# A change to a kernel

A Trainium2 kernel in Tile for eight cores. Each change is traced through the code before it is run; then its result is given, and at the end why.

## The inputs

From the reference program:

~~~python
kernel_name = 'mk_adj_resnorm_d2_adj_r2_4a912c'
~~~

The reference program's inputs, by name, type and shape, before any split over the cores:

~~~text
x: bfloat16 [5120, 64]
adj: bfloat16 [5120, 5120]
L0_gnn_W_u: bfloat16 [64, 64]
L0_gnn_diag_u: bfloat16 [2048]
L0_gnn_par_u: bfloat16 [2]
L0_gnn_W_i: bfloat16 [64, 64]
L0_gnn_diag_i: bfloat16 [3072]
L0_gnn_par_i: bfloat16 [2]
L0_gnn_ln_gamma: bfloat16 [64]
L0_gnn_ln_beta: bfloat16 [64]
L1_gnn_t: bfloat16 [1]
L1_gnn_B: bfloat16 [64, 64]
L1_gnn_W1: bfloat16 [65, 128]
L1_gnn_b1: bfloat16 [128]
L1_gnn_W2: bfloat16 [128, 64]
L1_gnn_b2: bfloat16 [64]
~~~

## The kernel

This version passes the check below.

~~~python
import concourse.bass as bass
import concourse.tile as tile
from concourse import mybir
from concourse.masks import make_identity
BF = mybir.dt.bfloat16
F32 = mybir.dt.float32
ALU = mybir.AluOpType
ACT = mybir.ActivationFunctionType
AX = mybir.AxisListType
N = 5120
D = 64
NC = 8
R = N // NC
P = 128
K = R // P
T = N // P
NU = 2048
TU = NU // P
E1 = D + 1
WARM = (5, 1, 0, 1, 2)
LEAD = 8
CHUNKS = (3,) + (2,) * 18 + (1,)
Q = T // NC
WARM_IN = (1, 1, 1, 1, 2)
FR = 4
def input_shard_spec():
    return {
        "adj": (("core_a", "core_b", "hbm"), None),
        "x": (("core_a", "core_b", "hbm"), None),
    }
ORDER = """
lt2 lo2 lt3 lo3 w0 lt4 lo4 w1 lt5 lo5 w2 lt6 lo6 w3 lt7 lo7 w4 z.0 z.8 zo0 zsend0 z.9 z.10 z.11 lt8 lo8 z.12
lt9 lo9 z.13 lt10 lo10 z.14 lt11 lo11 z.15 lt12 lo12 zo1 zsend1 z.16 lt13 lo13 z.17 lt14 lo14 z.18 lt15 lo15
z.19 lt16 lo16 z.20 lt17 lo17 z.21 lt18 lo18 z.22 lt19 lo19 z.23 lt20 lo20 zo2 zsend2 zr0 zg0 z.24 lt21 lo21
z.25 lt22 lo22 z.26 lt23 lo23 z.27 lt24 lo24 zr1 zg1 z.28 lt25 lo25 z.29 lt26 lo26 z.30 lt27 lo27 z.31 lt28
lo28 zo3 zsend3 z.32 lt29 lo29 z.33 lt30 lo30 z.34 lt31 lo31 z.35 lt32 lo32 zr2 zg2 z.36 lt33 lo33 z.37 lt34
lo34 z.38 lt35 lo35 z.39 lt36 lo36 lt38 zo4 lt37 lt39 lo38 zsend4 lo37 zr3 h00 h20 zr4 h10 zg3 h01 lo39 h11
zg4 h02 bt h03 bto h12 h04 hbias h13 sq0 hbo h14 r10 tg0 h21 tg1 h22 y0 sq1 h23 b0 r11 h24 a0 y1 h30 r20 sq2
b1 h31 n0 r12 h32 tg2 a1 f0 y2 h33 r21 fo0 h34 b2 n1 p0 h40 a2 sq3 po0 f1 h41 r13 bsend0 tg3 r22 h42 fo1 y3
h43 n2 p1 b3 h44 po1 a3 f2 s01 sq4 fo2 bsend1 r14 s00 tg4 r23 p2 s03 y4 hid0 n3 s04 b4 po2 s14 a4 bsend2 r24
s10 tanh f3 n4 s11 fo3 s02 lift p3 f4 s12 po3 fo4 s24 bsend3 th0 s20 drop1 p4 drop0 hid3 s22 po4 drop3 th3 in1
in0 in2 bsend4 s21 drop4 rsq drop2 s34 io0 s31 s30 gb1 gb2 in4 s41 gb0 in3 s44 b31 s40 io3 a31 s32 r31 b30 s42
n31 gb3 gb4 s13 a30 b32 xsend1 r30 s23 b34 a32 s33 a34 n30 r32 s43 r34 xsend0 n32 n34 xsend2 b33 xsend4 a33
r33 n33 xsend3
"""
ON_ACT = """
lo3 lo5 lo8 lo10 lo13 lo15 lo18 lo20 lo23 lo25 lo28 lo30 lo33 lo35 fo1 po1 lo37 lo38 zo0 zo1 zo2 zo3 zo4
""".split()
STORES = (1, 0, 4, 2, 3)
def kernel(tc, ins, outs):
    nc = tc.nc
    out = outs[0]
    x, adj = ins["x"], ins["adj"]
    groups = [list(range(NC))]
    q = tc.keep_in_program_order
    def bc(v, n):
        return v.unsqueeze(1).broadcast_to([P, n, D])
    with (
        tc.sbuf_pool(name="big", bufs=1) as big,
        tc.sbuf_pool(name="cst", bufs=1) as cst,
        tc.sbuf_pool(name="wk", bufs=1) as wk,
        tc.psum_pool(name="ps", bufs=1) as ps,
    ):
        bank = [ps.tile([P, 512], F32, name=f"bank{i}") for i in range(8)]
        dgr = cst.tile([T, P], BF, name="dgr")
        q(nc.gpsimd.dma_start(out=dgr[TU:T, :], in_=ins["L0_gnn_diag_i"][:].rearrange("(t p) -> t p", p=P)))
        q(nc.gpsimd.dma_start(out=dgr[0:TU, :], in_=ins["L0_gnn_diag_u"][:].rearrange("(t p) -> t p", p=P)))
        ident = cst.tile([P, P], BF, name="ident")
        make_identity(nc, ident[:])
        xx = cst.tile([P, K, 2, D], BF, name="xx")
        xo = xx[:, :, 0, :]
        w_sb = cst.tile([P, D], BF, name="w_sb")
        par = cst.tile([P, 2, 2], BF, name="par")
        a_sb = big.tile([P, K, N], BF, name="a_sb")
        vecs = cst.tile([P, 3, D], BF, name="vecs")
        b_sb = cst.tile([P, P], BF, name="b_sb")
        w1 = cst.tile([P, P], BF, name="w1")
        w1b = cst.tile([2, P], BF, name="w1b")
        tb = cst.tile([2, 1], BF, name="tb")
        w2 = cst.tile([P, D], BF, name="w2")
        a_view = adj[:, :].rearrange("(k p) c -> p k c", p=P)
        def load_a(i):
            lo, hi = sum(CHUNKS[:i]) * P, sum(CHUNKS[:i + 1]) * P
            q(nc.sync.dma_start(out=a_sb[:, :, lo:hi], in_=a_view[:, :, lo:hi]))
        q(nc.sync.dma_start(out=xo, in_=x[:, :].rearrange("(k p) f -> p k f", p=P)))
        load_a(0)
        q(nc.sync.dma_start(out=w_sb[0:D, :], in_=ins["L0_gnn_W_u"][:, :]))
        q(nc.sync.dma_start(out=w_sb[D:P, :], in_=ins["L0_gnn_W_i"][:, :]))
        for j, nm in enumerate(("L0_gnn_par_u", "L0_gnn_par_i")):
            q(nc.sync.dma_start(out=par[:, j, :], in_=ins[nm][:].unsqueeze(0).broadcast_to([P, 2])))
        small = [(vecs[:, j, :], ins[nm][:].unsqueeze(0).broadcast_to([P, D])) for j, nm in
                 enumerate(("L0_gnn_ln_gamma", "L0_gnn_ln_beta", "L1_gnn_b2"))]
        small += [(b_sb[0:D, 0:D], ins["L1_gnn_B"][:, :]), (w1[0:D, :], ins["L1_gnn_W1"][0:D, :]), (w2[:], ins["L1_gnn_W2"][:, :])]
        nc.scalar.preload_act_table(ACT.Abs_reciprocal_sqrt)
        zero = cst.tile([P, 512], BF, name="zero")
        q(nc.vector.memset(zero[:], 0.0))
        q(nc.vector.memset(b_sb[:], 0.0))
        q(nc.vector.memset(w1[:], 0.0))
        q(nc.vector.memset(tb[:], 1.0))
        side = cst.tile([P, T], F32, name="side")
        q(nc.vector.memset(side[:], 0.0))
        q(nc.vector.memset(side[0:D, 0:TU], 1.0))
        q(nc.vector.memset(side[D:P, TU:T], 1.0))
        cpar = cst.tile([P, T], F32, name="cpar")
        q(nc.vector.memset(cpar[:], 1.0))
        eps = cst.tile([P, 1], F32, name="eps")
        q(nc.vector.memset(eps[:], 1e-5))
        e_own = cst.tile([P, K, D], BF, name="e_own")
        at = big.tile([P, T, K, P], BF, name="at")
        zp_sb = [cst.tile([P, NC, D], BF, name=f"zp_sb{i}") for i in range(Q)]
        zr = [cst.tile([P, NC, D], BF, name=f"zr{i}") for i in range(Q)]
        zs = [cst.tile([P, D], BF, name=f"zs{i}") for i in range(Q)]
        zf = [cst.tile([P, NC, E1], BF, name=f"zf{i}") for i in range(Q)]
        for f in zf:
            q(nc.vector.memset(f[:, :, D:E1], 1.0))
        bT = cst.tile([P, D], BF, name="bT")
        x1 = cst.tile([P, K, P], BF, name="x1")
        q(nc.vector.memset(x1[:], 0.0))
        hb = cst.tile([P, 1], F32, name="hb")
        pid_v = nc.vector.partition_id()
        for i in range(1, len(CHUNKS)):
            load_a(i)
            if i >= 9 and small:
                dst, src = small.pop(0)
                q(nc.sync.dma_start(out=dst, in_=src))
        if True:
            zp = [bank[3 - i % 2][:].rearrange("p (r f) -> p r f", f=D) for i in range(Q)]
            pts = [b[:, 0:R // 2].bitcast(BF).rearrange("p (c r) -> p c r", r=P) for b in bank]
            def transpose_tile(t):
                pt = pts[4 + t % 4]
                for k in range(K):
                    q(nc.tensor.transpose(pt[:, k, :], a_sb[:, k, t * P:(t + 1) * P], ident[:]))
            def transpose_out(t, vector):
                pt = pts[4 + t % 4]
                if vector:
                    q(nc.vector.tensor_copy(at[:, t, :, :], pt))
                else:
                    q(nc.scalar.copy(at[:, t, :, :], pt))
            def z_tile(t):
                for k in range(K):
                    q(nc.tensor.matmul(zp[t // NC][:, t % NC, :], lhsT=a_sb[:, k, t * P:(t + 1) * P], rhs=e_own[:, k, :],
                                       start=(k == 0), stop=(k == K - 1)))
            def z_out(i):
                if f"zo{i}" in ON_ACT:
                    q(nc.scalar.copy(zp_sb[i][:], zp[i]))
                else:
                    q(nc.vector.tensor_copy(zp_sb[i][:], zp[i]))
            pw, pd = bank[0], bank[1]
            idle = pd[:]
            def warm(n):
                for _ in range(n):
                    q(nc.tensor.matmul(idle, lhsT=zero[:, 0:P], rhs=zero[:], start=True, stop=True))
            warm(WARM[0])
            psx = bank[2][:].bitcast(BF)
            xT = cst.tile([P, K, P], BF, name="xT")
            q(nc.vector.tensor_copy(xx[:, :, 1, :], xo))
            for k in range(K):
                q(nc.tensor.transpose(psx[:, k * P:(k + 1) * P], xx[:, k, :, :].rearrange("p j f -> p (j f)"), ident[:]))
            xs = cst.tile([P, K], F32, name="xs")
            q(nc.vector.tensor_reduce(xs[:], xo, axis=AX.X, op=ALU.add))
            xc = cst.tile([P, K, D], F32, name="xc")
            q(nc.vector.scalar_tensor_tensor(xc[:], xs[:].unsqueeze(2).broadcast_to([P, K, D]), -1.0 / D, xo,
                                             op0=ALU.mult, op1=ALU.add))
            q(nc.vector.tensor_tensor(xT[:], psx[:, 0:R].rearrange("f (k p) -> f k p", p=P),
                                      side[:, bass.ds(pid_v * K, K)].unsqueeze(2).broadcast_to([P, K, P]), op=ALU.mult))
            ws = cst.tile([P, 1], F32, name="ws")
            q(nc.vector.tensor_reduce(ws[:], w_sb[:], axis=AX.X, op=ALU.add))
            wc = cst.tile([P, D], BF, name="wc")
            q(nc.vector.scalar_tensor_tensor(wc[:], ws[:].broadcast_to([P, D]), -1.0 / D, w_sb[:], op0=ALU.mult, op1=ALU.add))
            parf = cst.tile([P, 2, 2], F32, name="parf")
            q(nc.gpsimd.tensor_copy(parf[:], par[:]))
            for j, (lo, hi) in enumerate(((0, TU), (TU, T))):
                q(nc.gpsimd.tensor_scalar(cpar[:, lo:hi], cpar[:, lo:hi], parf[:, j, 0:1], parf[:, j, 1:2], op0=ALU.mult, op1=ALU.mult))
            warm(WARM[1])
            for t in (0, 1):
                transpose_tile(t)
                transpose_out(t, False)
            psd = psx[:, R:R + T]
            q(nc.tensor.transpose(psd, dgr[:, :], ident[0:T, 0:T]))
            warm(WARM[2])
            for k in range(K):
                q(nc.tensor.matmul(pw[:, k * D:(k + 1) * D], lhsT=xT[:, k, :], rhs=wc[:], start=True, stop=True))
            dgc = cst.tile([P, K], F32, name="dgc")
            q(nc.vector.tensor_tensor(dgc[:], psd[:, bass.ds(pid_v * K, K)], cpar[:, bass.ds(pid_v * K, K)], op=ALU.mult))
            for k in range(K):
                q(nc.vector.scalar_tensor_tensor(e_own[:, k, :], pw[:, k * D:(k + 1) * D], dgc[:, k:k + 1], xc[:, k, :],
                                                 op0=ALU.mult, op1=ALU.add))
            q(nc.gpsimd.dma_start(out=w1b[0:1, :], in_=ins["L1_gnn_W1"][D:D + 1, :]))
            q(nc.gpsimd.dma_start(out=w1b[1:2, :], in_=ins["L1_gnn_b1"][:].unsqueeze(0)))
            q(nc.gpsimd.dma_start(out=tb[0:1, :], in_=ins["L1_gnn_t"][:].unsqueeze(0)))
            res2 = wk.tile([P, K, D], F32, name="res2")
            gam = wk.tile([P, E1], F32, name="gam")
            q(nc.gpsimd.memset(gam[:, D:E1], 1.0))
            q(nc.gpsimd.tensor_copy(gam[:, 0:D], vecs[:, 0, :]))
            q(nc.gpsimd.tensor_tensor(res2[:], xo, bc(vecs[:, 1, :], K), op=ALU.add))
            q(nc.gpsimd.tensor_tensor(res2[:], res2[:], xo, op=ALU.add))
        xg = [wk.tile([P, NC, D], BF, name=f"xg{k}") for k in range(K)]
        fin = [wk.tile([P // FR, NC, FR * D], BF, name=f"fin{k}") for k in range(K)]
        x1T = wk.tile([P, K, P], BF, name="x1T")
        xb = wk.tile([P, K, D], BF, name="xb")
        hg = wk.tile([P, K, E1], F32, name="hg")
        y = wk.tile([P, K, D], F32, name="y")
        st = wk.tile([P, K, 6], F32, name="st")
        mv = wk.tile([P, 3, K, 2], F32, name="mv")
        rs = wk.tile([P, 3, K], F32, name="rs")
        sq = wk.tile([P, K, D], F32, name="sq")
        base = wk.tile([P, K, D], BF, name="base")
        x1p = wk.tile([P, K, D], F32, name="x1p")
        nb = wk.tile([P, K, D], F32, name="nb")
        hT = wk.tile([P, K, P], BF, name="hT")
        x2 = wk.tile([P, K, D], BF, name="x2")
        cc = None
        if True:
            hb_ = [bank[i] for i in (0, 1, 2, 4, 3)]
            hs = [b[:, 0:E1] for b in hb_]
            gs = [b[:, 0:D] for b in hb_]
            def copy(name, dst, src):
                if name in ON_ACT:
                    q(nc.scalar.copy(dst, src))
                else:
                    q(nc.vector.tensor_copy(dst, src))
            def z_send(i):
                inc = cc.remote_dma_broadcast_einops(zr[i][:], zp_sb[i][:], remote_sem=cc.sems[i],
                                                     rearrange="R P S F -> S P R F")
                cc.wait_inc(cc.sems[i], inc, acquire=[zr[i][:]])
            def z_sum(i):
                with nc.allow_low_precision("A^T e is stored as bf16"):
                    q(nc.vector.tensor_reduce(zs[i][:], zr[i][:].rearrange("p r f -> p f r"), axis=AX.X, op=ALU.add))
            def z_gather(i):
                inc = cc.remote_dma_broadcast_einops(zf[i][:, :, 0:D], zs[i][:], remote_sem=cc.sems[Q + i],
                                                     repeat="R p f -> S p R f")
                cc.wait_inc(cc.sems[Q + i], inc, acquire=[zf[i][:, :, 0:D]])
            def h_part(k, i):
                for r in range(NC):
                    q(nc.tensor.matmul(hs[k], lhsT=at[:, i * NC + r, k, :], rhs=zf[i][:, r, :],
                                       start=(i == 0 and r == 0), stop=(i == Q - 1 and r == NC - 1)))
            def square(k):
                q(nc.scalar.activation(sq[:, k, :], hs[k][:, 0:D], ACT.Square, accum_out=mv[:, 0, k, 0:1]))
            def times_gamma(k):
                q(nc.vector.tensor_tensor(hg[:, k, :], hs[k], gam[:], op=ALU.mult))
            def rstd(j, k, var, scale):
                q(nc.scalar.activation(rs[:, j, k:k + 1], var, ACT.Abs_reciprocal_sqrt, bias=eps[:], scale=scale))
            def residual(k):
                q(nc.vector.scalar_tensor_tensor(y[:, k, :], hg[:, k, 0:D], rs[:, 0, k:k + 1], res2[:, k, :],
                                                 op0=ALU.mult, op1=ALU.add))
            def bn(k, src):
                q(nc.vector.bn_stats(out=st[:, k, :], in_=src))
            def bn2(j, k):
                q(nc.vector.bn_aggr(out=mv[:, j, k, :], in_=st[:, k, :]))
            def norm2(k):
                q(nc.vector.tensor_scalar(x1[:, k, 0:D], y[:, k, :], mv[:, 1, k, 0:1], rs[:, 1, k:k + 1],
                                          op0=ALU.subtract, op1=ALU.mult))
            flips = [bank[7][:, (k % 2) * D:(k % 2 + 1) * D].bitcast(BF) for k in range(K)]
            def flip_b():
                q(nc.tensor.transpose(bank[7][:, 3 * D:4 * D].bitcast(BF), b_sb[:], ident[:]))
            def flip_b_out():
                q(nc.vector.tensor_copy(bT[:], bank[7][:, 3 * D:4 * D].bitcast(BF)[:, 0:D]))
            def flip(k):
                q(nc.tensor.transpose(flips[k], x1[:, k, :], ident[:]))
            def flip_out(k):
                copy(f"fo{k}", x1T[:, k, :], flips[k])
            xm = [bank[6][:, k * D:(k + 1) * D] for k in range(K)]
            def proj(k):
                q(nc.tensor.matmul(xm[k], lhsT=x1T[:, k, :], rhs=bT[:], start=True, stop=True))
            def proj_out(k):
                copy(f"po{k}", xb[:, k, :], xm[k])
            def xb_send(k):
                inc = cc.remote_dma_broadcast_einops(xg[k][:], xb[:, k, :], remote_sem=cc.sems[k], repeat="R p f -> S p R f")
                cc.wait_inc(cc.sems[k], inc, acquire=[xg[k][:]])
            def spread(c, k):
                last = order.index(f"s{c}{k}") > order.index(f"gb{k}")
                for r in range(NC):
                    q(nc.tensor.matmul(gs[k], lhsT=at[:, r * K + c, k, :], rhs=xg[c][:, r, :],
                                       start=(c == 0 and r == 0), stop=(last and c == K - 1 and r == NC - 1)))
            def spread_base(k):
                last = order.index(f"gb{k}") > order.index(f"s{K - 1}{k}")
                q(nc.tensor.matmul(gs[k], lhsT=ident[:], rhs=base[:, k, :], start=False, stop=last))
            def z_first():
                for t in range(LEAD):
                    z_tile(t)
            hid = {0: bank[5][:, 0:3 * P], 3: bank[7][:, 2 * P:4 * P]}
            def hidden(lo, hi):
                q(nc.tensor.matmul(hid[lo], lhsT=w1[:], rhs=x1T[:, lo:hi, :].rearrange("f k p -> f (k p)"),
                                   start=True, stop=True))
            def hidden_out(lo, hi):
                q(nc.scalar.activation(hT[:, lo:hi, :].rearrange("h k p -> h (k p)"), hid[lo], ACT.Tanh, bias=hb[:]))
            def hidden_bias():
                q(nc.tensor.matmul(bank[7][:, 2 * D:2 * D + 1], lhsT=w1b[:], rhs=tb[:], start=True, stop=True))
            def hidden_bias_out():
                q(nc.vector.tensor_copy(hb[:], bank[7][:, 2 * D:2 * D + 1]))
            def table(f):
                q(nc.scalar.preload_act_table(f))
            pu = bank[5][:, 0:K * D]
            def lift():
                q(nc.gpsimd.tensor_tensor(x1p[:], x1[:, :, 0:D], bc(vecs[:, 2, :], K), op=ALU.add))
            def drop(k):
                q(nc.vector.scalar_tensor_tensor(nb[:, k, :], xb[:, k, :], hg[:, k, D:E1], x1p[:, k, :],
                                                 op0=ALU.mult, op1=ALU.subtract))
            def intra(k):
                q(nc.tensor.matmul(pu[:, k * D:(k + 1) * D], lhsT=hT[:, k, :], rhs=w2[:], start=True, stop=True))
            def intra_out(lo, hi):
                q(nc.vector.tensor_tensor(base[:, lo:hi, :].rearrange("p k f -> p (k f)"), pu[:, lo * D:hi * D],
                                          nb[:, lo:hi, :].rearrange("p k f -> p (k f)"), op=ALU.subtract))
            def norm3(k):
                q(nc.vector.tensor_scalar(x2[:, k, :], gs[k], mv[:, 2, k, 0:1], rs[:, 2, k:k + 1],
                                          op0=ALU.subtract, op1=ALU.mult))
            def x_send(k):
                inc = cc.remote_dma_broadcast_einops(fin[k][:], x2[:, k, :], remote_sem=cc.sems[K + k],
                                                     repeat="R (p i) f -> S p R (i f)", sizes={"i": FR})
                cc.wait_inc(cc.sems[K + k], inc, acquire=[fin[k][:]])
            steps = {"lift": (lift,), "bt": (flip_b,), "bto": (flip_b_out,), "hbias": (hidden_bias,), "hbo": (hidden_bias_out,), "tanh": (table, ACT.Tanh), "hid0": (hidden, 0, 3),
                     "hid3": (hidden, 3, 5), "th0": (hidden_out, 0, 3), "th3": (hidden_out, 3, 5),
                     "rsq": (table, ACT.Abs_reciprocal_sqrt), "io0": (intra_out, 0, 3), "io3": (intra_out, 3, 5)}
            for k in range(K):
                steps.update({
                    f"zsend{k}": (z_send, k), f"zr{k}": (z_sum, k), f"zg{k}": (z_gather, k), f"bsend{k}": (xb_send, k),
                    f"sq{k}": (square, k), f"tg{k}": (times_gamma, k),
                    f"r1{k}": (rstd, 0, k, mv[:, 0, k, 0:1], 1.0 / D), f"y{k}": (residual, k), f"b{k}": (bn, k, y[:, k, :]),
                    f"a{k}": (bn2, 1, k), f"r2{k}": (rstd, 1, k, mv[:, 1, k, 1:2], 1.0), f"n{k}": (norm2, k),
                    f"f{k}": (flip, k), f"fo{k}": (flip_out, k), f"p{k}": (proj, k), f"po{k}": (proj_out, k),
                    f"drop{k}": (drop, k), f"in{k}": (intra, k),
                    f"gb{k}": (spread_base, k),
                    f"b3{k}": (bn, k, gs[k]), f"a3{k}": (bn2, 2, k), f"r3{k}": (rstd, 2, k, mv[:, 2, k, 1:2], 1.0),
                    f"n3{k}": (norm3, k), f"xsend{k}": (x_send, k)})
                for c in range(K):
                    steps[f"s{c}{k}"] = (spread, c, k)
                    steps[f"h{k}{c}"] = (h_part, k, c)
            for i in range(Q):
                steps[f"zo{i}"] = (z_out, i)
            for t in range(T):
                if t >= LEAD:
                    steps[f"z.{t}"] = (z_tile, t)
                if t >= 2:
                    steps[f"lt{t}"] = (transpose_tile, t)
                    steps[f"lo{t}"] = (transpose_out, t, f"lo{t}" not in ON_ACT)
            steps["z.0"] = (z_first,)
            steps.update({f"w{i}": (warm, n) for i, n in enumerate(WARM_IN)})
            order = ORDER.split()
            assert sorted(order) == sorted(steps)
            cut = 1 + order.index(f"zg{Q - 1}")
            def run(part):
                for name in part:
                    steps[name][0](*steps[name][1:])
            with tc.collective(replica_groups=groups, shared_outs=[h[:] for h in zr + zf], sems=2 * Q) as cc:
                run(order[:cut])
            with tc.collective(replica_groups=groups, shared_outs=[g[:] for g in xg + fin], sems=2 * K) as cc:
                run(order[cut:])
        o_view = out[:, :].rearrange("(d k p i) f -> k p d (i f)", d=NC, k=K, i=FR)
        for i, k in enumerate(STORES):
            eng = nc.sync if i % 2 == 0 else nc.scalar
            eng.dma_start(out=o_view[k], in_=fin[k][:])
~~~

## The check

Each version is built for the chip and then run in the instruction-level simulator with its race detector on. The run must end, and the outputs must be finite and agree with the reference within bounds. A version can fail by a data race, a semaphore race, a deadlock, NaN or inf, wrong values, a read of memory that it has not written, or a refusal by the build. The simulator fills memory that was never written with NaN and refuses most reads of bytes that still belong to an earlier tile. Tile gives a tile its slot at its first write; tiles of one tag take their slots in the order in which the code first writes them, while other ready work may be reordered; a deadlock over slots is found when the kernel is built.

## Change 1, to the kernel above

~~~diff
--- before.py
+++ after.py
@@ -19,6 +19,7 @@
 E1 = D + 1
 WARM = (5, 1, 0, 1, 2)
 LEAD = 8
+RING = 7
 CHUNKS = (3,) + (2,) * 18 + (1,)
 Q = T // NC
 WARM_IN = (1, 1, 1, 1, 2)
@@ -29,19 +30,19 @@
         "x": (("core_a", "core_b", "hbm"), None),
     }
 ORDER = """
-lt2 lo2 lt3 lo3 w0 lt4 lo4 w1 lt5 lo5 w2 lt6 lo6 w3 lt7 lo7 w4 z.0 z.8 zo0 zsend0 z.9 z.10 z.11 lt8 lo8 z.12
-lt9 lo9 z.13 lt10 lo10 z.14 lt11 lo11 z.15 lt12 lo12 zo1 zsend1 z.16 lt13 lo13 z.17 lt14 lo14 z.18 lt15 lo15
-z.19 lt16 lo16 z.20 lt17 lo17 z.21 lt18 lo18 z.22 lt19 lo19 z.23 lt20 lo20 zo2 zsend2 zr0 zg0 z.24 lt21 lo21
-z.25 lt22 lo22 z.26 lt23 lo23 z.27 lt24 lo24 zr1 zg1 z.28 lt25 lo25 z.29 lt26 lo26 z.30 lt27 lo27 z.31 lt28
-lo28 zo3 zsend3 z.32 lt29 lo29 z.33 lt30 lo30 z.34 lt31 lo31 z.35 lt32 lo32 zr2 zg2 z.36 lt33 lo33 z.37 lt34
-lo34 z.38 lt35 lo35 z.39 lt36 lo36 lt38 zo4 lt37 lt39 lo38 zsend4 lo37 zr3 h00 h20 zr4 h10 zg3 h01 lo39 h11
-zg4 h02 bt h03 bto h12 h04 hbias h13 sq0 hbo h14 r10 tg0 h21 tg1 h22 y0 sq1 h23 b0 r11 h24 a0 y1 h30 r20 sq2
-b1 h31 n0 r12 h32 tg2 a1 f0 y2 h33 r21 fo0 h34 b2 n1 p0 h40 a2 sq3 po0 f1 h41 r13 bsend0 tg3 r22 h42 fo1 y3
-h43 n2 p1 b3 h44 po1 a3 f2 s01 sq4 fo2 bsend1 r14 s00 tg4 r23 p2 s03 y4 hid0 n3 s04 b4 po2 s14 a4 bsend2 r24
-s10 tanh f3 n4 s11 fo3 s02 lift p3 f4 s12 po3 fo4 s24 bsend3 th0 s20 drop1 p4 drop0 hid3 s22 po4 drop3 th3 in1
-in0 in2 bsend4 s21 drop4 rsq drop2 s34 io0 s31 s30 gb1 gb2 in4 s41 gb0 in3 s44 b31 s40 io3 a31 s32 r31 b30 s42
-n31 gb3 gb4 s13 a30 b32 xsend1 r30 s23 b34 a32 s33 a34 n30 r32 s43 r34 xsend0 n32 n34 xsend2 b33 xsend4 a33
-r33 n33 xsend3
+lt2 lo2 lt3 lo3 w0 lt4 lo4 w1 lt5 lo5 w2 lt6 lo6 w3 lt7 lo7 w4 z.0 a8. a9. z.8 zo0 zsend0 z.9 z.10 z.11 lt8
+lo8 a10. z.12 lt9 lo9 z.13 lt10 lo10 a11. z.14 lt11 lo11 z.15 lt12 lo12 a12. zo1 zsend1 z.16 lt13 lo13 z.17
+lt14 lo14 a13. zr0 zg0 z.18 lt15 lo15 z.19 lt16 lo16 a14. z.20 lt17 lo17 z.21 lt18 lo18 a15. z.22 lt19 lo19
+z.23 lt20 lo20 a16. zo2 zsend2 z.24 lt21 lo21 z.25 lt22 lo22 a17. zr1 zg1 z.26 lt23 lo23 z.27 lt24 lo24 a18.
+z.28 lt25 lo25 z.29 lt26 lo26 a19. z.30 lt27 lo27 z.31 lt28 lo28 zo3 zsend3 z.32 lt29 lo29 z.33 lt30 lo30 zr2
+zg2 z.34 lt31 lo31 h00 z.35 lt32 lo32 h10 z.36 lt33 lo33 h20 z.37 lt34 lo34 h30 z.38 lt35 lo35 h40 z.39 lt36
+lo36 lt38 zo4 lt37 lt39 lo38 zsend4 lo37 zr3 zr4 zg3 h01 lo39 h11 zg4 h02 bt h03 bto h12 h04 hbias h13 sq0 hbo
+h14 r10 tg0 h21 tg1 h22 y0 sq1 h23 b0 r11 h24 a0 y1 r20 sq2 b1 h31 n0 r12 h32 tg2 a1 f0 y2 h33 r21 fo0 h34 b2
+n1 p0 a2 sq3 po0 f1 h41 r13 bsend0 tg3 r22 h42 fo1 y3 h43 n2 p1 b3 h44 po1 a3 f2 s01 sq4 fo2 bsend1 r14 s00
+tg4 r23 p2 s03 y4 hid0 n3 s04 b4 po2 s14 a4 bsend2 r24 s10 tanh f3 n4 s11 fo3 s02 lift p3 f4 s12 po3 fo4 s24
+bsend3 th0 s20 drop1 p4 drop0 hid3 s22 po4 drop3 th3 in1 in0 in2 bsend4 s21 drop4 rsq drop2 s34 io0 s31 s30
+gb1 gb2 in4 s41 gb0 in3 s44 b31 s40 io3 a31 s32 r31 b30 s42 n31 gb3 gb4 s13 a30 b32 xsend1 r30 s23 b34 a32 s33
+a34 n30 r32 s43 r34 xsend0 n32 n34 xsend2 b33 xsend4 a33 r33 n33 xsend3
 """
 ON_ACT = """
 lo3 lo5 lo8 lo10 lo13 lo15 lo18 lo20 lo23 lo25 lo28 lo30 lo33 lo35 fo1 po1 lo37 lo38 zo0 zo1 zo2 zo3 zo4
@@ -71,7 +72,15 @@
         xo = xx[:, :, 0, :]
         w_sb = cst.tile([P, D], BF, name="w_sb")
         par = cst.tile([P, 2, 2], BF, name="par")
-        a_sb = big.tile([P, K, N], BF, name="a_sb")
+        a_first = big.tile([P, K, CHUNKS[0] * P], BF, name="a_first")
+        a_ring = [big.tile([P, K, 2 * P], BF, name=f"a_ring{i}") for i in range(RING)]
+        a_of, a_buf = [], []
+        for i, n in enumerate(CHUNKS):
+            a_of += [i] * n
+            a_buf.append(a_ring[(i - 1) % RING] if i else a_first)
+        def a_block(t, k):
+            j = t - sum(CHUNKS[:a_of[t]])
+            return a_buf[a_of[t]][:, k, j * P:(j + 1) * P]
         vecs = cst.tile([P, 3, D], BF, name="vecs")
         b_sb = cst.tile([P, P], BF, name="b_sb")
         w1 = cst.tile([P, P], BF, name="w1")
@@ -81,7 +90,7 @@
         a_view = adj[:, :].rearrange("(k p) c -> p k c", p=P)
         def load_a(i):
             lo, hi = sum(CHUNKS[:i]) * P, sum(CHUNKS[:i + 1]) * P
-            q(nc.sync.dma_start(out=a_sb[:, :, lo:hi], in_=a_view[:, :, lo:hi]))
+            q(nc.sync.dma_start(out=a_buf[i][:, :, 0:hi - lo], in_=a_view[:, :, lo:hi]))
         q(nc.sync.dma_start(out=xo, in_=x[:, :].rearrange("(k p) f -> p k f", p=P)))
         load_a(0)
         q(nc.sync.dma_start(out=w_sb[0:D, :], in_=ins["L0_gnn_W_u"][:, :]))
@@ -118,18 +127,20 @@
         q(nc.vector.memset(x1[:], 0.0))
         hb = cst.tile([P, 1], F32, name="hb")
         pid_v = nc.vector.partition_id()
-        for i in range(1, len(CHUNKS)):
+        def load_more(i):
             load_a(i)
             if i >= 9 and small:
                 dst, src = small.pop(0)
                 q(nc.sync.dma_start(out=dst, in_=src))
+        for i in range(1, RING + 1):
+            load_more(i)
         if True:
             zp = [bank[3 - i % 2][:].rearrange("p (r f) -> p r f", f=D) for i in range(Q)]
             pts = [b[:, 0:R // 2].bitcast(BF).rearrange("p (c r) -> p c r", r=P) for b in bank]
             def transpose_tile(t):
                 pt = pts[4 + t % 4]
                 for k in range(K):
-                    q(nc.tensor.transpose(pt[:, k, :], a_sb[:, k, t * P:(t + 1) * P], ident[:]))
+                    q(nc.tensor.transpose(pt[:, k, :], a_block(t, k), ident[:]))
             def transpose_out(t, vector):
                 pt = pts[4 + t % 4]
                 if vector:
@@ -138,7 +149,7 @@
                     q(nc.scalar.copy(at[:, t, :, :], pt))
             def z_tile(t):
                 for k in range(K):
-                    q(nc.tensor.matmul(zp[t // NC][:, t % NC, :], lhsT=a_sb[:, k, t * P:(t + 1) * P], rhs=e_own[:, k, :],
+                    q(nc.tensor.matmul(zp[t // NC][:, t % NC, :], lhsT=a_block(t, k), rhs=e_own[:, k, :],
                                        start=(k == 0), stop=(k == K - 1)))
             def z_out(i):
                 if f"zo{i}" in ON_ACT:
@@ -333,6 +344,8 @@
                 if t >= 2:
                     steps[f"lt{t}"] = (transpose_tile, t)
                     steps[f"lo{t}"] = (transpose_out, t, f"lo{t}" not in ON_ACT)
+            for i in range(RING + 1, len(CHUNKS)):
+                steps[f"a{i}."] = (load_more, i)
             steps["z.0"] = (z_first,)
             steps.update({f"w{i}": (warm, n) for i, n in enumerate(WARM_IN)})
             order = ORDER.split()
~~~

### Trace

1. The diff, hunk by hunk.
 - `RING = 7` is a new constant.
 - ORDER gains steps `a8.` to `a19.`. It moves `zr0 zg0`, `zr1 zg1` and `zr2 zg2` earlier, and moves `h00 h10 h20 h30 h40` up among the last transposes and z tiles.
 - `a_sb` [P, 5, 5120] becomes `a_first` [P, 5, 384] and seven `a_ring` tiles [P, 5, 256]. `a_of`, `a_buf` and `a_block` map a tile to its buffer.
 - `load_a` writes into `a_buf[i]`.
 - The load loop becomes `load_more`, called at that place for i = 1..7 only. The small parameter loads sit inside it.
 - `transpose_tile` and `z_tile` read `a_block(t, k)`.
 - Steps `a8.` to `a19.` are bound to `load_more`.

2. Space. Before, `a_sb` held 5·5120·2 = 51200 bytes a partition. Now `a_first` is 5·384·2 = 3840 and the ring 7·5·256·2 = 17920, together 21760. The sum shrinks, so space is no concern.

3. Index arithmetic. CHUNKS has 1 + 18 + 1 = 20 entries and sums to 40 tiles. Tile 0 gives `a_of` 0 and j = 0. Tile 3 gives chunk 1, j = 3 - 3 = 0. Tile 18 gives chunk 8 (tiles 17, 18), j = 1, columns 128..255. Tile 39 gives chunk 19, j = 0, with hi - lo = 128. Every slice stays in its buffer.

4. Does any chunk overwrite a slot whose old tiles are still to be read? Chunk i ≥ 8 lands on chunk i - 7. `a8.` replaces chunk 1 (tiles 3, 4): lt3, lt4 and `z.0` (tiles 0 to 7) precede it. `a10.` replaces chunk 3 (tiles 7, 8): `z.8` and `lt8` precede it. `a13.` replaces chunk 6 (tiles 13, 14): `z.14` and `lt14` precede. `a19.` replaces chunk 12 (tiles 25, 26): `z.25`, `z.26` and `lt26` precede. Each in-between step follows the second `lt` of its old pair in the same way. Traced order puts the reads first, and Tile tracks the write-after-read dependency.

5. Are new chunks loaded before their first reader is traced? Chunk 8 (tiles 17, 18) is at `a8.`, before `z.17`. Chunk 15 (tiles 31, 32) is at `a15.`, before `z.31`. Chunk 19 (tile 39) is at `a19.`, before `z.39`. A load waits on PE work of tiles at least 13 earlier, and that PE work needs only older chunks, so no cycle forms on the sync queue.

6. The small loads ride on `if i >= 9 and small:`. Before, the loop ran i = 1..19 ahead of the compute section, so all six entries were traced there. Now `for i in range(1, RING + 1)` reaches only i = 7, and pops nothing. The entries go at `a9.` (gamma, `vecs[:, 0, :]`), `a10.` (beta, `vecs[:, 1, :]`), `a11.` (b2), `a12.` (B), `a13.` (W1) and `a14.` (W2), all inside `run(order[:cut])`.

7. Who reads them, and when? `flip_b` reads `b_sb` at `bt`, after `a12.`; the hidden, `w2` and lift readers are later still. Those close. Two readers, however, lie in the first `if True:` block, before ORDER runs: `q(nc.gpsimd.tensor_copy(gam[:, 0:D], vecs[:, 0, :]))` and `q(nc.gpsimd.tensor_tensor(res2[:], xo, bc(vecs[:, 1, :], K), op=ALU.add))`.

8. Could something else have written `vecs` before? The `nc.vector.memset` calls cover `zero`, `b_sb`, `w1`, `tb`, `side`, `cpar`, `eps`, `zf` and `x1`; no memset covers `vecs`. The only writers are the three small entries. In traced order the GpSimd copy therefore precedes the gamma DMA, so the dependency Tile sees is write-after-read: the DMA must wait for the copy. The copy reads bytes that nothing has written, on every schedule, and the tile has not even been given its slot by a first write. The beta read fails likewise.

9. The moved h parts. `hb_` lists banks 0, 1, 2, 4, 3 for k = 0..4. `h00` and `h10` use banks 0 and 1, last used for `pw` and for warm-up; `zf[0]` is gathered by then and `at` tiles 0 to 7 are written. `h20` uses bank 2, which held zp[3]; `zo3` precedes it. These three close.

10. `h30` opens a group in bank 4, columns 0..64, after `lo34`. Next comes `lt36`, and `pts[4 + 36 % 4]` is bank 4. Its transposes write the float columns 0..319 over the partial sum. The Trainium skill's PSUM page says a transpose of 2-byte elements overwrites and clears the bank's bits whatever its flag. `h31`, with start False, then does not add to the lost part. Row block 3 of the product loses its i = 0 terms.

11. `h40` opens a group in bank 3. zp[4] is `bank[3 - 4 % 2]`, also bank 3, and is live from `z.32` until `zo4`, which comes later. `h40` overwrites tile 32's columns 0..63 plus column 64 of tile 33 before they are copied out. Then `z.39` issues with `start=(k == 0)`, and by the same page that clears the whole bank's bits over all quadrants, so the later h41 overwrites rather than adds. All of this is ordered by PE program order, so on the chip the values would be finite but wrong.

12. The earlier `zr0 zg0`: `zr0` follows `zsend0` and its acquire on `zr[0]`, and `zg0` follows `zr0`. `zr1` follows `zsend1`, `zr2` follows `zsend2`. Each uses its own semaphore index, so nothing is shared anew.

13. Weighing. The ring itself is sound. Two faults stand: the parameter loads slipped behind their readers (step 8), and two h groups opened in banks still in use (steps 10, 11). Both are certain. The `vecs` read comes first in program order, ahead of any ORDER step, and touches memory never written; it should be reported before the wrong sums can reach an output. The forecast is a failure by a read of unwritten memory, with NaN as its nearest alternative name.

Verdict before the run: it reads memory that it has not written, or goes out of bounds (chance of passing: 2 in 100).

### Result

The version read memory that it had not written, or went out of bounds.

~~~text
concourse.bass_interp.WorkerFailure: Worker process crashed during simulation: 1 (exit code 1), 2 (exit code 1), 3 (exit code 1), 4 (exit code 1), 5 (exit code 1), 6 (exit code 1), 7 (exit code 1), 8 (exit code 1)
Worker 1 raised RuntimeError: Attempt to read data for sbuf tensor vecs_133 (id: 19) accessed memory that's uninitialized
(The other workers' errors are in this exception's `raised`, and on stderr.)
~~~

## Trying a fix

Step 8 found it: worker 1's uninitialized `vecs_133` is the tile `vecs`. Popping from i = 2 supplies its gamma and beta loads before the GpSimd reads. Steps 10 and 11 found the masked slips: `h30` must follow `lo36` and `h40` must follow `zo4`.

~~~diff
--- before.py
+++ after.py
@@ -36,6 +36,6 @@
 z.23 lt20 lo20 a16. zo2 zsend2 z.24 lt21 lo21 z.25 lt22 lo22 a17. zr1 zg1 z.26 lt23 lo23 z.27 lt24 lo24 a18.
 z.28 lt25 lo25 z.29 lt26 lo26 a19. z.30 lt27 lo27 z.31 lt28 lo28 zo3 zsend3 z.32 lt29 lo29 z.33 lt30 lo30 zr2
-zg2 z.34 lt31 lo31 h00 z.35 lt32 lo32 h10 z.36 lt33 lo33 h20 z.37 lt34 lo34 h30 z.38 lt35 lo35 h40 z.39 lt36
-lo36 lt38 zo4 lt37 lt39 lo38 zsend4 lo37 zr3 zr4 zg3 h01 lo39 h11 zg4 h02 bt h03 bto h12 h04 hbias h13 sq0 hbo
+zg2 z.34 lt31 lo31 h00 z.35 lt32 lo32 h10 z.36 lt33 lo33 h20 z.37 lt34 lo34 z.38 lt35 lo35 z.39 lt36
+lo36 lt38 zo4 lt37 lt39 lo38 zsend4 lo37 h30 h40 zr3 zr4 zg3 h01 lo39 h11 zg4 h02 bt h03 bto h12 h04 hbias h13 sq0 hbo
 h14 r10 tg0 h21 tg1 h22 y0 sq1 h23 b0 r11 h24 a0 y1 r20 sq2 b1 h31 n0 r12 h32 tg2 a1 f0 y2 h33 r21 fo0 h34 b2
 n1 p0 a2 sq3 po0 f1 h41 r13 bsend0 tg3 r22 h42 fo1 y3 h43 n2 p1 b3 h44 po1 a3 f2 s01 sq4 fo2 bsend1 r14 s00
@@ -130,5 +130,5 @@
         def load_more(i):
             load_a(i)
-            if i >= 9 and small:
+            if i >= 2 and small:
                 dst, src = small.pop(0)
                 q(nc.sync.dma_start(out=dst, in_=src))
~~~

The calls for i = 2 to 7 pop exactly six small loads, all after their memsets and before any reader. `h30` then opens bank 4 after its last transpose is copied out, and `h40` opens bank 3 after `zo4`; `h31` and `h41` still follow. No space or step is added. The remaining risk is an ordering fault hidden so far among the ring loads or earlier gathers, which looks small, so a pass is expected. Chance of passing: 90 in 100.

The patched version passed the check.

The pass confirms the two edits together; neither was run alone, so the move of `h30` and `h40` is not proven necessary by a run, and the patched version was not run on a chip. It cures the fault and keeps the ring and the early `h00`, `h10` and `h20`. It gives up `h30` and `h40` among the last z tiles and issues one small load right after each of the chunks 2 to 7.

## Why change 1 failed

A load protects a read only if it is traced before it: traced after, it becomes a write that waits for the read. The order comes from the code and the failure from the message. Before the change the loop ran i = 1..19 ahead of the compute block, so all six small loads came first. A chip would be harmed too, since gamma and beta would be taken from whatever SBUF held.

The trace in hindsight. Steps 6 to 8 decided it and hold. Steps 10 and 11 named a second fault by the code; it was never run, because the first fault ended the run. The patched version has neither. It keeps the ring, the moved `zr` and `zg` steps and the early `h00`, `h10`, `h20`, so the simulator met no fault in what steps 4, 5, 9 and 12 closed.

To carry over. When a load loop is cut short and its tail moved into later steps, list every other load that rode on the tail's indices and check that each of its readers is still traced after it.
